# A change to a kernel

A Trainium2 kernel in raw Bass. Each change is traced through the code before it is run; then its result is given, and at the end why.

## The inputs

From the reference program:

~~~python
kernel_name = 'mk_hybrid_d1_jaxref_r8_fc9cd8'
~~~

The reference program's inputs, by name, type and shape:

~~~text
L0_attn_a_x: float32 [1, 1024, 256]
L0_attn_a_wq: float32 [2048, 256]
L0_attn_a_wk: float32 [512, 256]
L0_attn_a_wv: float32 [512, 256]
L0_attn_a_wo: float32 [256, 2048]
L0_attn_b_in_proj_w: float32 [1156, 256]
L0_attn_b_conv_w: float32 [640, 4]
L0_attn_b_conv_b: float32 [640]
L0_attn_b_dt_bias: float32 [4]
L0_attn_b_A_log: float32 [4]
L0_attn_b_D: float32 [4]
L0_attn_b_norm_w: float32 [512]
L0_attn_b_out_proj_w: float32 [256, 512]
L0_ffn_gate_w: float32 [8, 256]
L0_ffn_w_up: float32 [704, 256]
L0_ffn_w_gate: float32 [704, 256]
L0_ffn_w_down: float32 [256, 704]
L0_ffn_up_A: float32 [8, 16, 256]
L0_ffn_up_B: float32 [8, 704, 16]
L0_ffn_gate_A: float32 [8, 16, 256]
L0_ffn_gate_B: float32 [8, 704, 16]
L0_ffn_down_A: float32 [8, 16, 704]
L0_ffn_down_B: float32 [8, 256, 16]
~~~

## The kernel

This version passes the check below. Parts that the changes do not touch are left out, as marked.

~~~python
from contextlib import ExitStack
import numpy as np
import concourse.bass as bass
from concourse import mybir
F32 = mybir.dt.float32
F32R = mybir.dt.float32r
BF16 = mybir.dt.bfloat16
U16 = mybir.dt.uint16
U32 = mybir.dt.uint32
ALU = mybir.AluOpType
ACT = mybir.ActivationFunctionType
AX = mybir.AxisListType
P = 128
T = 1024
# ... lines 15 to 17 left out
HALF = T // 2
# ... lines 19 to 23 left out
HEADS, KV, HD = 16, 4, 128
GROUP = HEADS // KV
SINK, WINDOW = 4, 32
QB, NB_Q = 30, 3
QT_LEN = QB * NB_Q
KB_WIN = QB + WINDOW
KBLK = SINK + KB_WIN
# ... lines 31 to 47 left out
ALPHA = 2.0
SLOTS = 2
INNER, NH, STATE, CONV = 512, 4, 64, 4
CB = 6
# ... lines 52 to 56 left out
PR_CW, PR_CB, PR_NW, PR_D, PR_DTB, PR_AL, PR_GW = 0, 24, 30, 34, 38, 42, 46
# ... lines 58 to 61 left out
PR_END = PR_WR + NT + SLOTS
# ... lines 63 to 77 left out
def build(nc, ins, out, phases=4):
    ctx = ExitStack()
    with ctx:
# ... lines 81 to 88 left out
        def at(name, shape, dt, offset):
            return nc.alloc_sbuf_tensor_at(name, shape, dt, offset=offset)
# ... lines 91 to 96 left out
        par = keep("params", [P, PR_END], F32)
# ... lines 98 to 110 left out
        A_PR = A_KW + -(-(W_SLOTS * NB_Q * KBLK * 4) // 32) * 32
        A_W = A_PR + -(-(3 * NB_Q * KBLK * 4) // 32) * 32 + 1056
# ... lines 113 to 122 left out
        PS = ctx.enter_context(nc.psum_tensor("psum", [P, 8, 512], F32))
        def bank(i):
            return PS[:, i, :]
# ... lines 126 to 146 left out
        def layer_norm(x_ready, xt_free, banks, banks_free):
# ... lines 148 to 160 left out
            def veps_dve(e, h):
                need(e, "aggr", HT * (h + 1))
                e.tensor_scalar(veps[:, HT * h:HT * h + HT], mv[:, HT * h:HT * h + HT, 1], LN_EPS, None,
                                ALU.add).then_inc(LN["veps"], 1)
# ... lines 165 to 183 left out
            def hi_act(e, h):
                for k in range(KB):
                    need(e, "tr", KB * h + k + 1)
                    e.activation(xT[:, HI, k, HALF * h:HALF * h + HALF], bank(banks[h][k]),
                                 ACT.Copy).then_inc(LN["hi"], 1)
# ... lines 189 to 210 left out
        def attention():
# ... lines 212 to 247 left out
            WQ = [loads.index(f"wq{g}") + 1 for g in range(KV)]
            WO = [loads.index(f"wo{g}") + 1 for g in range(KV)]
            def part(n, which):
                return parts[loads[n]][:, which].rearrange("p a b -> p (a b)")
# ... lines 252 to 265 left out
            assert len(y_tile) == KV * NT
# ... lines 267 to 272 left out
            def weight_free(e, n):
                name, g = loads[n][:2], n
                if name == "wq" and n >= WQ[2] - 1:
                    g = WQ.index(n + 1)
                    e.wait_ge(s_q, (g - 1) * 2 * GROUP)
                if name == "wo":
                    g = WO.index(n + 1)
# ... lines 280 to 287 left out
            def sync(e):
                for n, name in enumerate(loads):
# ... lines 290 to 297 left out
                    if n == 3:
                        e.dma_start(cb_bits[:, :], ins["cb"]).then_inc(s_cb, 16)
                        e.dma_start(par[:, :], ins["par"]).then_inc(s_par, 16)
                        e.dma_start(cf[:, P:], ins["cf"][:, P:]).then_inc(s_par, 16)
            def w_hi(e, n):
                e.wait_ge(s_raw[n % 4], 16 * (n // 4 + 1))
                weight_free(e, n)
                e.activation(part(n, HI), raw[:, n % 4, :], ACT.Copy).then_inc(s_wh, 1)
# ... lines 306 to 309 left out
            def wk_hi(e, pair):
                e.wait_ge(s_raw[0], 16)
                seg = slice(pair * 2 * HD, (pair + 1) * 2 * HD)
                e.activation(wk_hl[:, HI, :, seg], wk_raw[:, :, seg], ACT.Copy).then_inc(s_wh, 1)
# ... lines 314 to 325 left out
            def gather(e, copy, which, k):
                src = xT[:, which, k, :]
                copy(xg_hl[:, which, k, 0:NJ - 2, SINK:NKEY], f32(win(src, NJ - 2)))
                copy(xg_hl[:, which, k, NJ - 2, SINK:NKEY], f32(src[:, T - KWIN:T]))
                return copy(xg_hl[:, which, k, :, 0:SINK], f32(repeat(xT[:, which, k, 0:SINK], NJ - 1)))
            def pe(e):
# ... lines 332 to 334 left out
                def keys(g, h):
# ... lines 336 to 338 left out
                    for k in range(KB):
                        if g == 0:
                            ln["ready_part"](e, h, k)
                        m = three(e, bank(4 * (1 - h) + g), lambda w: wk_hl[:, w, k, g * HD:(g + 1) * HD],
                                  lambda w: xT[:, w, k, HALF * h:HALF * h + HALF], k == 0, k == KB - 1)
# ... lines 344 to 354 left out
                def queries(n):
                    g, h = n // (2 * GROUP), n % GROUP
                    half = n // GROUP % 2
# ... lines 358 to 360 left out
                    for k in range(KB):
                        m = three(e, bank(7 if n == Q_PAIR else 6), lambda w: wq_hl[:, g % 2, w, k, h * HD:(h + 1) * HD],
                                  lambda w: xT[:, w, k, HALF * half:HALF * half + HALF], k == 0, k == KB - 1)
# ... lines 364 to 366 left out
                def scores(u):
# ... lines 368 to 372 left out
                    e.wait_ge(s_qt, g * 2 * GROUP + (GROUP if Q0[j] + QN[j] <= HALF else 2 * GROUP))
# ... lines 374 to 377 left out
                    else:
                        w = windowed.index(u)
# ... lines 380 to 455 left out
            def act(e):
# ... lines 457 to 463 left out
                for k in range(KB):
                    gather(e, lambda o, i: e.activation(o, i, ACT.Copy), HI, k).then_inc(s_xg, 1)
                ln["ready"](e)
                for k in range(KB):
                    gather(e, lambda o, i: e.activation(o, i, ACT.Copy), LO, k).then_inc(s_xg, 1)
                def q_evac(n):
                    h, half, g = n % GROUP, n // GROUP % 2, n // (2 * GROUP)
                    e.wait_ge(s_q, n + 1)
                    if g and half == 0:
                        e.wait_ge(s_s, (g - 1) * NJ + 6)
                    if g and half == 1:
                        e.wait_ge(s_s, g * NJ)
                    e.activation(qT[:, HALF * half:HALF * half + HALF, h], bank(7 if n == Q_PAIR else 6), ACT.Copy,
                                 scale=float(HD) ** -0.5).then_inc(s_qt, 1)
# ... lines 478 to 489 left out
                for j in range(NJ):
                    e.wait_ge(s_v, j + 1)
                    e.activation(v_hl[0:NK[j], HI, j, :], bank(4 + j % 2)[0:NK[j], :], ACT.Copy).then_inc(s_vhi, 1)
# ... lines 493 to 498 left out
                e.activation(gw_hl[:, GW_PARTS:], ident[:, 0:GW_PAD - GW_PARTS], ACT.Copy, scale=0.0)
                e.activation(gw_parts[:, :, HI, :], par[:, PR_GW:PR_CS].rearrange("p (k n) -> p k n", k=KB),
                             ACT.Copy).then_inc(s_gwh, 1)
                def pT_hi(u):
# ... lines 503 to 506 left out
                    e.activation(pT_hl[0:nk, u % 2, HI, 0:n], bank(2 + u % 2)[0:nk, 0:n], ACT.Copy).then_inc(s_phi, 1)
                def oT_hi(u):
# ... lines 509 to 514 left out
                    e.activation(out_view(oT_hl[:, HI], j), out_psum(u, j), ACT.Copy).then_inc(s_ohi, 1)
# ... lines 516 to 528 left out
            def dve(e):
                def keys_out(g, h):
                    e.wait_ge(s_k, KV * h + g + 1)
                    e.tensor_copy(kT[:, g, HALF * h:HALF * h + HALF], bank(4 * (1 - h) + g)).then_inc(s_kev, 1)
# ... lines 533 to 558 left out
                def row_max(u):
# ... lines 560 to 569 left out
                    e.tensor_tensor(masked, bank(u % 2)[0:rows, 0:n].rearrange("p (n k) -> p n k", n=parts),
                                    (cb[0:rows, B_M0:B_M1] if j == 0 else cb[0:rows, B_M1:B_END])
                                    .rearrange("p (n k) -> p n k", n=parts), ALU.add).then_inc(s_mask, 1)
# ... lines 573 to 585 left out
                e.tensor_tensor(gw_parts[:, :, LO, :], par[:, PR_GW:PR_CS].rearrange("p (k n) -> p k n", k=KB),
# ... lines 587 to 597 left out
                def add(n):
# ... lines 599 to 601 left out
                    e.tensor_tensor(x[:, n % NT, :], bank(7)[:, 0:D], x[:, n % NT, :], ALU.add).then_inc(s_add, 1)
# ... lines 603 to 605 left out
                for i in range(STEPS):
                    if i == NU:
                        add(y_tile[i])
# ... lines 609 to 621 left out
                    if i in y_tile and i != NU:
                        add(y_tile[i])
# ... lines 624 to 692 left out
        f_near = at("ffn_w_raw", [P, F_NEAR], F32, A_W)
        f_far = at("ffn_w_raw_far", [P, F_END - F_NEAR], F32, A_Q + 16384)
        assert A_V + 2 * F_END * 4 <= A_W and 4 * F_NEAR <= 16384 and 4 * (F_END - F_NEAR) <= 16384
        F_EVENTS = dict(lg=2, lgt=2, lgr=2, lgc=2, m8=NT, ix=NT, ixf=2, hot=4, top_dve=7, top_pe=4, ex=SLOTS,
                        wb=4, wbc=4, u=4, uhi=4, ulo=4, mk=4, mk0=2, mk1=2, mk2=2, um=16,
                        da=4, dd0=4, dd=4, dh=4, dl=4, y=4, add=4)
        F_EVENTS |= dict(wrh=1, wr0=1, wr1=1)
        F_EVENTS |= dict(z=4, cx=4, mx=2)
        F_EVENTS |= {n: 2 * HB for n in "a b d sil0 sil1 t0 t1 ch0 ch1 mix mxh mxl".split()} | dict(chh=4 * HB, chl=4 * HB)
        FS = {n: sem(f"ffn_{n}") for n in F_EVENTS}
        TOP_DVE = {n: i + 1 for i, n in enumerate(("mt", "gm", "dg", "nmc", "rs", "wt", "wlo"))}
        TOP_PE = {n: i + 1 for i, n in enumerate(("mtT", "nm", "sum", "wT"))}
        def ffn(tag, first, before):
            um_hl = at(f"{tag}_um", [P, 2, SLOTS, 2, 2, HALF], F32R, A_Q)
# ... lines 707 to 710 left out
            us_hl = at(f"{tag}_us", [P, 2, 2, 2, HALF], F32R, U_CH + 8192)
            assert U_CH + 24576 <= 229344
            ch_hl = at(f"{tag}_ch_hl", [P, 2, SLOTS, 2, HALF], F32R, A_W)
            mix_hl = at(f"{tag}_mix_hl", [P, 2, 2, HALF], F32R, A_W + 16384)
            sil = at(f"{tag}_sil", [P, SLOTS, HALF], F32, A_W + 24576)
            tt = at(f"{tag}_t", [P, SLOTS, HALF], F32, A_W + 28672)
            lgT = at(f"{tag}_lgT", [GW_K, HALF], F32, A_W + 30720)
            ch = at(f"{tag}_ch", [P, 2, SLOTS, HALF], F32, U_CH)
            mix = at(f"{tag}_mix", [P, 2, HALF], F32, U_CH + 8192)
            dd = at(f"{tag}_dd", [P, 3, HALF], F32, U_CH + 12288)
            d_hl = at(f"{tag}_d_hl", [P, 2, HALF], F32R, U_CH + 18432)
            wr = at(f"{tag}_weight_rows", [P, P], F32R, A_W + 16384)[:, :]
            w_rep = at(f"{tag}_weights_repeated", [P, P], F32, A_W + 16896)[:, :]
            slot_rows = at(f"{tag}_slot_rows", [P, SLOTS, P], F32R, A_W + 17408)
            wr_rhs = at(f"{tag}_weight_rows_rhs", [P, 2, HT, P], F32R, A_W + 20480)
# ... lines 726 to 741 left out
            def upA(which, w, k):
                o = (F_UPA, F_GTA)[which] + k * P
# ... lines 744 to 751 left out
            def w_hi(e, n):
                e.wait_ge(s_fraw[n], 16)
                e.activation(w_hl[:, HI, piece(n)], raw(n), ACT.Copy).then_inc(s_fwh, 1)
# ... lines 755 to 758 left out
            def half(h):
                return slice(HALF * h, HALF * h + HALF)
# ... lines 761 to 770 left out
            def logits(e, h):
                ln["ready"](e, h)
                e.wait_ge(s_gwl, 1)
                for k in range(KB):
                    for w in (HI, LO):
                        m = e.matmul(bank((1, 6)[h]), gw_hl[:, k * GW_K:k * GW_K + P], xT[:, w, k, half(h)],
# ... lines 777 to 787 left out
            def top(e, h):
                seg = slice(32 * h, 32 * h + 32)
                need(e, "lgr", h + 1)
                e.tensor_reduce(lg[:, seg].rearrange("p (t n) -> p t n", t=HT),
                                bank((1, 6)[h])[:, 0:HT * GW_K].rearrange("p (t w n) -> p t n w", t=HT, w=2),
                                AX.X, ALU.add).then_inc(FS["lgc"], 1)
# ... lines 794 to 805 left out
            def lora_a(e, h, parts=(0, 1)):
# ... lines 807 to 812 left out
                for which in parts:
                    for k in range(KB):
                        m = three(e, bank(4 + which), lambda w: upA(which, w, k),
                                  lambda w: xT[:, w, k, half(h)], k == 0, k == KB - 1)
                    m.then_inc(FS["u"], 1)
            MASK_BANK = ((4, 5), (3, 3))
            LORA_COLS = (slice(0, HALF // 2), slice(HALF // 2, HALF))
            MASK_STEP = HB - 2
            ORDER = list(range(HB)) + [0, 1, 2, HB - 1] + list(range(3, HB - 1))
            PACKED = [i for i in range(N) if ORDER[i] == HB - 1]
            assert len(ORDER) == N and PACKED[0] == MASK_STEP + 1
# ... lines 824 to 835 left out
            def to_bank(i, which):
                return bank(i % 2 if i in PACKED else 2 * which + i % 2)
            def base_x(e, i, parts=(0, 1)):
# ... lines 839 to 844 left out
                for which in parts[:1] if b == HB - 1 else parts:
                    if i >= 2:
                        need(e, "t1" if which or i - 2 in PACKED else "sil1", i - 1)
                    for k in range(KB):
                        three(e, bank(2 * which + i % 2), lambda w: blk(w, b, (FB_UP, FB_GT)[which] + k * P),
                              lambda w: xT[:, w, k, half(h)], k == 0, k == KB - 1)
            def base_lora(e, i):
# ... lines 852 to 854 left out
                for which in range(2):
                    m = three(e, to_bank(i, which), lambda w: blk(w, b, (FB_UPB, FB_GTB)[which]),
                              lambda w: um_hl[:, h, 0, which, w, :], False, True, skip_group_check=True)
                m.then_inc(FS["a"], 1)
            def pe(e):
                def second(i):
# ... lines 861 to 864 left out
                    for which in range(2):
                        if i % HB == 0 and which:
                            need(e, "um", 8 * h + 8)
                        m = three(e, to_bank(i, which), lambda w: blk(w, b, (FB_UPB, FB_GTB)[which]),
                                  lambda w: um_hl[:, h, 1, which, w, :], False, True, skip_group_check=True)
# ... lines 870 to 899 left out
                def down(i):
# ... lines 901 to 924 left out
                    for t in range(HT):
                        if h == 1 and opens and t % 2 == 0:
                            need(e, "add", t // 2 + 1)
# ... lines 928 to 970 left out
            def act(e):
                def split(*pieces):
                    if first:
                        for n in pieces:
                            w_hi(e, n)
                def a_hi(h, parts=(0, 1)):
                    for which in parts:
                        need(e, "u", 2 * h + which + 1)
                        e.activation(us_hl[:, h, which, HI, :], bank(4 + which), ACT.Copy,
                                     scale=ALPHA).then_inc(FS["uhi"], 1)
                def mask_out(h, s):
                    need(e, "mk", 2 * h + s + 1)
                    e.activation(mT[:, s, half(h)], bank(MASK_BANK[h][s]), ACT.Copy).then_inc(FS[("mk0", "mk1")[s]], 1)
                if first:
                    before["kv_done"](e)
                split(0, 1, 2)
# ... lines 987 to 990 left out
                e.activation(lgT[:, :], bank(6)[0:GW_K, :], ACT.Copy).then_inc(FS["lgt"], 1)
# ... lines 992 to 994 left out
                split(3)
                for n in range(SLOTS):
                    e.activation(slot_rows[:, n, :], ones, ACT.Copy, scale=par[:, WR_SLOT + n:WR_SLOT + n + 1])
# ... lines 998 to 1002 left out
                def silu(i, s):
                    need(e, "ab"[s], i + 1)
                    if i >= 1:
                        need(e, f"t{s}", i)
                    packed = i in PACKED
                    rows, at_rows = (slice(0, REST), slice(REST, P)) if packed else (slice(0, P), slice(0, P))
                    e.activation(sil[at_rows, s, :], bank(i % 2)[rows, :], ACT.Silu).then_inc(FS[f"sil{s}"], 1)
# ... lines 1010 to 1012 left out
                e.activation(wr, bank(7)[:, 2 * P:3 * P], ACT.Copy).then_inc(FS["wrh"], 1)
                silu(0, 0)
                need(e, "top_dve", TOP_DVE["wlo"])
                for t in range(HT):
                    m = e.activation(wr_rhs[:, 0, t, :], f32(wr), ACT.Copy, scale=par[:, WR_HALF + t:WR_HALF + t + 1])
                m.then_inc(FS["wr0"], 1)
                def weights_out(h):
                    for s in range(SLOTS):
                        need(e, "wb", 2 * h + s + 1)
                        e.activation(wb[:, s, half(h)], bank(wb_bank(h, s)), ACT.Copy).then_inc(FS["wbc"], 1)
                silu(0, 1)
                weights_out(0)
                def hi_slot(i, s):
# ... lines 1026 to 1028 left out
                    e.activation(ch_hl[:, i % 2, s, HI, :], ch[:, i % 2, s, :], ACT.Copy).then_inc(FS["chh"], 1)
                def hi_parts(i):
# ... lines 1031 to 1038 left out
                    e.activation(mix_hl[:, i % 2, HI, :], mix[:, i % 2, :], ACT.Copy).then_inc(FS["mxh"], 1)
                def lora_hi(h):
                    for n, cols in enumerate(LORA_COLS):
# ... lines 1042 to 1044 left out
                        e.activation(d_hl[:, HI, cols], dd[:, 2, cols], ACT.Copy).then_inc(FS["dh"], 1)
                for i in range(N + 1):
# ... lines 1047 to 1050 left out
                    if 1 <= i < N:
                        silu(i, 0)
                    if i == 1:
                        split(4)
                    if i >= 2:
                        silu(i - 1, 1)
# ... lines 1057 to 1062 left out
                    if i == 1:
                        split(5)
                    if i == 2:
                        split(6, 7)
                    if i == MASK_STEP and first:
                        e.wait_ge(s_fwl, HB + 1)
                        stacked = slice(F_BLK + (HB - 1) * FB + FB_DN, F_BLK + HB * FB)
                        e.activation(w_hl[0:REST, HI, stacked], f32(w_hl[0:REST, LO, stacked]),
                                     ACT.Copy).then_inc(s_fwx, 1)
# ... lines 1072 to 1079 left out
            def dve(e):
                def split(*pieces):
                    if first:
                        for n in pieces:
                            w_lo(e, n)
# ... lines 1085 to 1090 left out
                def a_lo(h, parts=(0, 1)):
                    for which in parts:
                        need(e, "uhi", 2 * h + which + 1)
                        e.scalar_tensor_tensor(out=us_hl[:, h, which, LO, :], in0=bank(4 + which), scalar=ALPHA,
                                               in1=f32(us_hl[:, h, which, HI, :]), op0=ALU.mult,
                                               op1=ALU.subtract).then_inc(FS["ulo"], 1)
                def mask_diff(h):
                    need(e, "mk0", h + 1)
                    need(e, "mk1", h + 1)
                    e.tensor_tensor(mT[:, 2, half(h)], mT[:, 1, half(h)], mT[:, 0, half(h)],
# ... lines 1101 to 1109 left out
                def masked(h, *parts):
                    for n in parts:
                        s, which, w = n // 4, n // 2 % 2, n % 2
# ... lines 1113 to 1117 left out
                        e.tensor_tensor(um_hl[:, h, s, which, w, :], f32(us_hl[:, h, which, w, :]),
                                        mT[:, (0, 2)[s], half(h)], ALU.mult).then_inc(FS["um"], 1)
# ... lines 1120 to 1123 left out
                split(2)
# ... lines 1125 to 1152 left out
                e.scalar_tensor_tensor(out=wr, in0=f32(wr), scalar=par[:, CS_LO:CS_LO + 1], in1=bank(7)[:, 2 * P:3 * P],
                                       op0=ALU.mult, op1=ALU.add).then_inc(FS["top_dve"], 1)
                gated(0, 0)
                masked(0, 6, 7)
                split(3)
                gated(0, 1)
                def slot(i, s):
# ... lines 1160 to 1169 left out
                    if i - 2 in PACKED:
                        need(e, "cx", 2 * PACKED.index(i - 2) + s + 1)
                    e.tensor_tensor(ch[:, i % 2, s, :], tt[:, s, :], wb[:, s, half(h)], ALU.mult).then_inc(FS[f"ch{s}"], 1)
                def mixed(i):
# ... lines 1174 to 1177 left out
                    if i - 2 in PACKED:
                        need(e, "mx", PACKED.index(i - 2) + 1)
                    e.tensor_tensor(mix[:, i % 2, :], ch[:, i % 2, 0, :], ch[:, i % 2, 1, :], ALU.add).then_inc(FS["mix"], 1)
# ... lines 1181 to 1193 left out
                def lora_mask(h):
                    if h:
                        need(e, "dl", 2 * h)
                    for s in range(SLOTS):
                        need(e, "da", 2 * h + s + 1)
                        e.scalar_tensor_tensor(out=dd[:, s, :], in0=bank(6 + s), scalar=ALPHA, in1=mT[:, s, half(h)],
                                               op0=ALU.mult, op1=ALU.mult).then_inc(FS["dd0"], 1)
                    need(e, "dd0", 2 * (h + 1))
                    for cols in LORA_COLS:
                        e.tensor_tensor(dd[:, 2, cols], dd[:, 0, cols], dd[:, 1, cols], ALU.add).then_inc(FS["dd"], 1)
# ... lines 1204 to 1209 left out
                def add(h, *banks):
                    for b in banks:
                        need(e, "y", 2 * h + b + 1)
                        t = HT * h + 2 * b
                        e.tensor_tensor(x[:, t:t + 2, :], bank(4 + b).rearrange("p (t n) -> p t n", t=2),
                                        x[:, t:t + 2, :], ALU.add).then_inc(FS["add"], 1)
                for i in range(N + 1):
# ... lines 1217 to 1233 left out
                    if i == HB + 2:
                        add(0, 0)
                        gated(i - 1, 1)
                        add(0, 1)
# ... lines 1238 to 1251 left out
                    if 1 <= i <= 4:
                        split(i + 3)
# ... lines 1254 to 1265 left out
                add(1, 0, 1)
            def pool(e):
                ln["rstd"](e, 1)
                need(e, "top_dve", TOP_DVE["wlo"])
                for t in range(HT):
                    m = e.tensor_scalar(wr_rhs[:, 1, t, :], f32(wr), par[:, WR_HALF + HT + t:WR_HALF + HT + t + 1], None,
# ... lines 1272 to 1299 left out
            phase.update(sync=sync, pe=pe, act=act, dve=dve, pool=pool, split0=split0,
# ... lines 1301 to 1303 left out
                         x_ready=lambda e, t: need(e, "add", t // 2 + 1),
                         xt_free=lambda e, h: need(e, "a", HB * (h + 1)),
                         free=lambda e: need(e, "add", 4),
# ... lines 1307 to 1310 left out
        def mixer(before):
# ... lines 1312 to 1314 left out
            assert M_CUTS[1] == W0 and M_CUTS[2] - M_CUTS[1] == M_CUTS[3] - M_CUTS[2] == 2 * W0
# ... lines 1316 to 1319 left out
            assert 4 * M_END <= 14336
            sd = at("ssd_small", [P, 13 * 32], F32, GAP + 4096)
            assert GAP + 4096 + 13 * 128 <= A_W
            zs = at("silu_z", [P, NH, T], F32, A_W + 8192)
            dt_in = at("dt_in", [P, T], F32, A_W + 24576)
            cb_pre = at("conv_cb", [P, T], F32, A_W + 28672)
# ... lines 1326 to 1328 left out
            halo = small[:, 0:CB * (CONV - 1)].rearrange("p (b k) -> p b k", b=CB)
            parts = small[:, 64:64 + CB * (CONV - 1)].rearrange("p (b k) -> p b k", b=CB)
            carry = small[:, 32:32 + CB * (CONV - 1)].rearrange("p (b k) -> p b k", b=CB)
            V, AV, E1, TWO, RATIO, SQ, SERIES, R1, SP, DT, DA, RL = (sd[:, 32 * i:32 * i + 32] for i in range(12))
            AN, VE, RI = sm[:, 0:4], sm[:, 8:16], sm[:, 16:24]
            slots = ([A_Q + 2048 * i for i in range(7)] + [A_Q + 16384 + 2048 * i for i in range(8)]
                     + [A_W + 2048 * i for i in range(4)] + [A_W + 24576, A_W + 26624, A_W + 28672])
# ... lines 1336 to 1342 left out
            mask_r = at("mask_f32r", [P, NH, P], F32R, A_Q + 73728)[:, :, :]
            g2s = at("gated_sq_sum", [P, 2, P], F32, A_Q + 8192)
            ident_r = at("ident_f32r", [P, P], F32R, A_Q + 9216)[:, :]
            rhs_col = at("cumsum_rhs_col", [P, NH, P], F32R, A_Q + 10240)[:, :, :]
            Lm_at, xdd_at = slots[0:2], slots[4:6]
            Lm, xd, xdd, wt = (pair(n) for n in ("decay", "x_dt", "x_dt_decay", "w_mix"))
            CONVS = [0] + list(range(2, CB))
            ce, st, gy = (pair(n) for n in ("c_exp", "state", "gated"))
            g2 = [at(f"gated_sq{n}", [P, NH, P], F32, slots.pop(0))[:, :, :] for n in range(2)]
            g_hi = at("g_hi", [P, NH, P], F32R, slots.pop(0))[:, :, :]
            g_lo = at("g_lo", [P, NH, P], F32R, slots.pop(0))[:, :, :]
            LAST = (NT - 2, NT - 1)
            g_last = {c: [at(f"g_hi_last{c % 2}", [P, NH, P], F32R, xdd_at[c % 2])[:, :, :],
# ... lines 1356 to 1361 stand in the diff
            assert A_Q + 81408 <= 229344
            TAPS = CONV - 1
# ... lines 1364 to 1370 stand in the diff
            phase = {"next": {}}
            upto = cf[:, C_UPTO:C_UPTO + P]
            DT_DONE = 15
            LOG_SERIES = (2.00000001, 0.66666322, 0.40024595, 0.27965158, 0.28157778)
            NB = CB + NH
            order = ([(b, 0) for b in (0, 1, 6, 7, 8, 9, 2, 3, 4, 5)]
                     + [(b, 1) for b in (1, 0, 2, 3, 4, 5, 6, 7, 8, 9)])
            IN_BANK = [0, 2, 1, 3, 6, 1, 2, 4, 5, 0, 6, 1, 3, 2, 4, 5, 6, 7, 6, 7]
            is_conv = lambda b: b != 1 and b < CB
# ... lines 1380 to 1396 stand in the diff
                return slice(M_CUTS[n], M_CUTS[n + 1])
            def w_part(b, which, k):
                if b < 2:
                    return w0[which][:, (b * KB + k) * P:(b * KB + k + 1) * P]
                w, o = (wc_hl, 2) if b < CB else (wz_hl, CB)
                return w[:, which, ((b - o) * KB + k) * P:((b - o) * KB + k + 1) * P]
            W_ORDER = ("0", "out", "z", "c")
            WL_ORDER = ("out", "0", "dt", "z", "c")
            def w_hi0(e):
                e.wait_ge(S["raw"], 16 * 4)
                e.activation(w0[HI], m_raw[:, piece(0)], ACT.Copy).then_inc(S["wh"], 1)
            def w_lo0(e):
                e.wait_ge(S["wh"], W_ORDER.index("0") + 1)
                e.tensor_tensor(w0[LO], m_raw[:, piece(0)], f32(w0[HI]), ALU.subtract).then_inc(S["wl"], 1)
                e.wait_ge(S["wl"], WL_ORDER.index("0") + 1)
                second = lambda w: w0[w][:, KB * P:2 * KB * P].rearrange("p (k n) -> p k n", k=KB)[:, :, NH:DT_ROWS]
                e.tensor_copy(second(HI), f32(second(LO))).then_inc(S["wl"], 1)
            def w_hi_out(e):
                for h in range(NH):
                    o = M_OUT + h * D
                    m = e.activation(w_out[HI][:, h * D:(h + 1) * D], m_raw[:, o:o + D], ACT.Copy,
                                     scale=par[:, PR_NW + h:PR_NW + h + 1])
                m.then_inc(S["wh"], 1)
            def w_lo_out(e):
                e.wait_ge(S["wh"], W_ORDER.index("out") + 1)
                for h in range(NH):
                    o = M_OUT + h * D
                    m = e.scalar_tensor_tensor(out=w_out[LO][:, h * D:(h + 1) * D], in0=m_raw[:, o:o + D],
                                               scalar=par[:, PR_NW + h:PR_NW + h + 1],
                                               in1=f32(w_out[HI][:, h * D:(h + 1) * D]), op0=ALU.mult, op1=ALU.subtract)
                m.then_inc(S["wl"], 1)
            def w_hi_in(e):
                before["um1_done"](e)
                e.activation(wz_hl[:, HI, :], m_raw[:, piece(2)], ACT.Copy).then_inc(S["wh"], 1)
                e.activation(wc_hl[:, HI, :], m_raw[:, piece(1)], ACT.Copy).then_inc(S["wh"], 1)
            def w_lo_z(e):
                e.wait_ge(S["wh"], W_ORDER.index("z") + 1)
                e.tensor_tensor(wz_hl[:, LO, :], m_raw[:, piece(2)], f32(wz_hl[:, HI, :]),
                                ALU.subtract).then_inc(S["wl"], 1)
            def w_lo_conv(e):
                e.wait_ge(S["wh"], W_ORDER.index("c") + 1)
                e.tensor_tensor(wc_hl[:, LO, :], m_raw[:, piece(1)], f32(wc_hl[:, HI, :]),
                                ALU.subtract).then_inc(S["wl"], 1)
            def in_proj(e, n):
                b, h = order[n]
                e.wait_ge(S["wl"], WL_ORDER.index("0" if b < 2 else "c" if b < CB else "z") + 1)
                former = [m for m in range(n) if IN_BANK[m] == IN_BANK[n]]
                if former:
                    bank_taken(e, former[-1])
                if b == 1:
                    e.wait_ge(S["wl"], WL_ORDER.index("dt") + 1)
                    for k in range(KB):
                        for w in (HI, LO):
                            m = e.matmul(bank(IN_BANK[n]), w_part(b, HI, k), xT[:, w, k, half(h)],
                                         start=k == 0 and w == HI, stop=k == KB - 1 and w == LO)
                else:
                    for k in range(KB):
                        m = three(e, bank(IN_BANK[n]), lambda w: w_part(b, w, k), lambda w: xT[:, w, k, half(h)],
# ... lines 1455 to 1464 left out
            def half(h):
                return slice(HALF * h, HALF * h + HALF)
# ... lines 1467 to 1472 left out
            def pe(e):
# ... lines 1474 to 1491 left out
                conv_done(e, 4)
# ... lines 1493 to 1499 left out
                def decays(c):
                    e.wait_ge(S["sel"], c + 1)
                    if c == 0:
# ... lines 1503 to 1505 left out
                        conv_done(e, 5)
# ... lines 1507 to 1513 left out
                    if c == 0:
                        conv_done(e, 7)
                        e.wait_ge(S["sl"], NC // 2)
                        e.wait_ge(S["bcz"], 1)
                    else:
                        e.wait_ge(S["bt"], c)
# ... lines 1520 to 1526 left out
                    if c == 0:
                        e.wait_ge(S["ipz"], len(others))
                        conv_done(e, NC - 1)
                        keep_busy(4, 6)
                        e.wait_ge(S["sl"], NC)
# ... lines 1532 to 1534 left out
                def outputs(c):
# ... lines 1536 to 1548 left out
                    if c < NT - 1:
                        e.wait_ge(S["xdd"], c + 1)
                        e.wait_ge(S["bt"], c + 1)
                        e.matmul(bank(5), btok[:, c % 2, :], xdd[c % 2].rearrange("p h l -> p (h l)"),
                                 start=True, stop=True).then_inc(S["St"], 1)
                def project(c):
                    if c == 0:
                        e.wait_ge(S["wl"], WL_ORDER.index("out") + 1)
                    if c >= 2:
                        e.wait_ge(S["fin"], c - 1)
                    folded = c in FOLDED
                    if folded:
                        e.wait_ge(S["gs"], FOLDED.index(c) + 1)
# ... lines 1562 to 1573 left out
                    m.then_inc(S["O"], 1)
# ... lines 1575 to 1579 left out
                    if i == NT + 1:
                        early(phase, "tr0", e)
                    if 1 <= i <= NT:
                        outputs(i - 1)
                for stage in ("logits0", "lora_a0", "logits_tr0", "base_x0"):
                    early(phase, stage, e)
            def act(e):
                def last_tap(n):
                    b, h = order[n]
                    e.wait_ge(S["ip"], n + 1)
                    if n == 0:
                        before["tt_done"](e)
                    if h == 0:
                        e.activation(halo[:, b, :], bank(IN_BANK[n])[:, HALF - TAPS:HALF], ACT.Copy)
# ... lines 1594 to 1599 stand in the diff
                    e.activation(dt_in[0:DT_ROWS, half(h)], bank(IN_BANK[n])[0:DT_ROWS, :], ACT.Copy).then_inc(S["ipz"], 1)
                def silu_z(n):
                    b, h = order[n]
                    e.wait_ge(S["ip"], n + 1)
                    e.activation(zs[:, b - CB, half(h)], bank(IN_BANK[n]), ACT.Silu).then_inc(S["ipz"], 1)
                def silu(i):
                    b, h = order[convs[i]]
                    conv_done(e, i)
                    if h:
                        e.wait_ge(S["join"], CONVS.index(b) + 1)
                    if b == 0:
                        e.wait_ge(S["bcz"], 1)
                        for n, rows in enumerate((slice(STATE, P), slice(0, STATE))):
                            m = e.activation(bcT[0:STATE, n, half(h)], cb_pre[rows, half(h)], ACT.Silu)
                        m.then_inc(S["sl"], 1)
# ... lines 1615 to 1631 stand in the diff
                e.activation(E1, AV, ACT.Exp, scale=-1.0).then_inc(S["dt_act"], 1)
                last_tap(12)
                silu(2)
                last_tap(13)
                silu(3)
                last_tap(14)
                last_tap(15)
                silu_z(16)
                silu(4)
                silu_z(17)
                silu(5)
                silu_z(18)
                silu(6)
                silu_z(19)
                for i in range(7, NC):
                    silu(i)
                for i in range(NT + 2):
                    c = i
                    if c < NT:
# ... lines 1651 to 1658 left out
                        e.activation(btok[:, c % 2, :], bank(2)[:, P:2 * P], ACT.Copy).then_inc(S["bt"], 1)
# ... lines 1660 to 1665 left out
                        for h in range(NH):
                            m = e.activation(xd[c % 2][:, h, :], bank(3)[:, tile(h)], ACT.Copy,
                                             scale=DT[:, c * NH + h:c * NH + h + 1])
# ... lines 1669 to 1672 left out
                    if 2 <= i <= NT - 1:
# ... lines 1674 to 1677 left out
                        for h in range(NH):
                            m = e.activation(st_t[:, h, :], st[c % 2][:, h, :], ACT.Copy,
                                             scale=DA[:, c * NH + h:c * NH + h + 1])
                        m.then_inc(S["st1"], 1)
                    if i in (0, HT - 1):
                        h = i // (HT - 1)
                        e.activation(xsD[:, NH - 1, half(h)], xs[:, NH - 1, half(h)], ACT.Copy,
                                     scale=par[:, PR_D + NH - 1:PR_D + NH]).then_inc(S["xda"], 1)
                    if i >= 2:
# ... lines 1687 to 1690 left out
                        elif c:
                            e.wait_ge(S["O"], c)
                        e.activation(g_part(c, HI), gy[c % 2], ACT.Copy).then_inc(S["ghi"], 1)
                        if c >= 2:
                            e.wait_ge(S["ss"], c - 1)
                        e.activation(g2[c % 2], gy[c % 2], ACT.Square).then_inc(S["g2"], 1)
                early(phase, "hi0", e)
            def dve(e):
                ln["stats"](e, *range(HT, NT))
                ln["veps"](e, 1)
                emitted = iter(CV_ORDER)
                def conv(*taps):
                    for i, d in taps:
                        assert next(emitted) == (i, d)
                        b, h = order[convs[i]]
# ... lines 1706 to 1721 stand in the diff
                e.wait_ge(S["dt_dve"], 1)
                e.tensor_tensor(t3(V), t3(V), repeat(par[:, PR_DTB:PR_DTB + NH], NT), ALU.add).then_inc(S["dt_dve"], 1)
# ... lines 1724 to 1730 stand in the diff
                e.wait_ge(S["cs"], 1)
                e.tensor_copy(cm, bank(0)[:, 0:P]).then_inc(S["cm"], 1)
                e.wait_ge(S["cm"], 1)
                e.scalar_tensor_tensor(out=cm, in0=f32(cm), scalar=par[:, CS_LO:CS_LO + 1], in1=bank(0)[:, 0:P],
                                       op0=ALU.mult, op1=ALU.add).then_inc(S["cm"], 1)
                e.tensor_copy(DA, bank(0)[:, P:P + NT * NH]).then_inc(S["cm"], 1)
                conv((6, 3), (7, 2), (8, 1), (7, 3), (8, 2), (9, 1), (8, 3), (9, 2), (9, 3))
                def mean_square(c):
                    e.wait_ge(S["O"], c + 1)
                    e.tensor_scalar(VE[:, c:c + 1], bank(6 + c % 2)[:, D:D + 1], 1.0 / INNER, 1e-5, ALU.mult,
                                    ALU.add).then_inc(S["ve"], 1)
                def mix(c):
                    if c >= 2:
                        e.wait_ge(S["Y"], c - 1)
                    e.wait_ge(S["bt"], c + 1)
# ... lines 1746 to 1750 left out
                def final(c):
                    e.wait_ge(S["ri"], c + 1)
                    e.scalar_tensor_tensor(out=x[:, c, :], in0=bank(6 + c % 2)[:, 0:D], scalar=RI[:, c:c + 1],
                                           in1=x[:, c, :], op0=ALU.mult, op1=ALU.add).then_inc(S["fin"], 1)
                def split(c):
                    e.wait_ge(S["ghi"], c + 1)
                    if c in LAST:
                        e.wait_ge(S["xdd"], c)
                    e.tensor_tensor(g_part(c, LO), gy[c % 2], f32(g_part(c, HI)), ALU.subtract).then_inc(S["glo"], 1)
                    if c in FOLDED:
                        e.wait_ge(S["g2"], c + 1)
                        if c >= 2:
                            e.wait_ge(S["ss"], c - 1)
                        e.tensor_reduce(g2s[:, c % 2, :], g2[c % 2].rearrange("p h l -> p l h"), AX.X,
                                        ALU.add).then_inc(S["gs"], 1)
                def new_state(c):
                    new = st[(c + 1) % 2]
                    e.wait_ge(S["St"], c + 1)
                    add = bank(5).rearrange("p (h l) -> p h l", h=NH)
                    if c:
                        e.wait_ge(S["st1"], c)
                        e.wait_ge(S["Y"], c)
                        e.tensor_tensor(new, add, st_t, ALU.add).then_inc(S["st"], 1)
                    else:
                        e.tensor_copy(new, add).then_inc(S["st"], 1)
                def with_skip(c):
# ... lines 1777 to 1782 left out
                    e.tensor_tensor(gy[c % 2], bank(4).rearrange("p (h l) -> p h l", h=NH), xsD[:, :, tile(c)],
                                    ALU.add).then_inc(S["y"], 1)
                for i in range(NT - 1):
# ... lines 1786 to 1791 left out
                    if i >= 2:
                        split(i - 2)
# ... lines 1794 to 1800 left out
                split(NT - 3)
# ... lines 1802 to 1806 left out
                split(NT - 2)
# ... lines 1808 to 1812 left out
                early(phase, "norm0", e, (1, 2, 3))
                split(NT - 1)
                mean_square(NT - 2)
                early(phase, "lo0", e)
                early(phase, "stats", e, NT - 3)
                final(NT - 2)
                early(phase, "stats", e, NT - 2)
                mean_square(NT - 1)
                final(NT - 1)
                early(phase, "stats", e, NT - 1)
                early(phase, "logits_copy0", e)
            t3 = lambda a: a.rearrange("p (t h) -> p t h", h=NH)
            def pool(e):
                before["free"](e)
# ... lines 1827 to 1833 stand in the diff
                    e.tensor_tensor(carry[:, tiles, :], halo[:, tiles, :], tap(0, TAPS), ALU.mult)
                    e.tensor_tensor(parts[:, tiles, 0:2], halo[:, tiles, 1:3], tap(1, 2), ALU.mult)
                    e.tensor_tensor(parts[:, tiles, 2:3], halo[:, tiles, 2:3], tap(2, 1), ALU.mult).then_inc(S["part"], 1)
                    e.wait_ge(S["part"], 3 * n + 1)
                    e.tensor_tensor(carry[:, tiles, 0:2], carry[:, tiles, 0:2], parts[:, tiles, 0:2],
                                    ALU.add).then_inc(S["part"], 1)
# ... lines 1840 to 1846 stand in the diff
                    n = b - 2
                    e.wait_ge(S["sl"], i + 1)
                    e.tensor_scalar(xsD[:, n, half(h)], xs[:, n, half(h)], par[:, PR_D + n:PR_D + n + 1], None,
                                    ALU.mult).then_inc(S["xd"], 1)
                done = [0]
                def step(i):
                    i.then_inc(S["dt_pool"], 1)
                    done[0] += 1
                    e.wait_ge(S["dt_pool"], done[0])
                def join(i):
                    b, h = order[convs[NC // 2 + i]]
                    out = dst(b)[:, HALF:HALF + TAPS]
                    conv_done(e, NC // 2 + i)
                    e.wait_ge(S["part"], 3 if b == 0 else 6)
                    e.tensor_tensor(out, out, carry[:, b, :], ALU.add).then_inc(S["join"], 1)
# ... lines 1862 to 1864 left out
                step(e.tensor_scalar(TWO, E1, 2.0, None, ALU.add))
# ... lines 1866 to 1869 left out
                step(e.tensor_scalar(SERIES, SQ, LOG_SERIES[4], LOG_SERIES[3], ALU.mult, ALU.add))
                for term in LOG_SERIES[2::-1]:
                    step(e.tensor_tensor(SERIES, SERIES, SQ, ALU.mult))
                    step(e.tensor_scalar(SERIES, SERIES, term, None, ALU.add))
                step(e.tensor_tensor(SP, SERIES, RATIO, ALU.mult))
                step(e.tensor_tensor(DT, SP, RL, ALU.add))
# ... lines 1876 to 1882 left out
                e.tensor_scalar(mask_r, repeat(upto, NH), -1.0, -MASKED, ALU.add, ALU.mult).then_inc(S["mb"], 1)
                join(0)
                e.wait_ge(S["cm"], 2)
                for h in range(NH):
                    m = e.tensor_scalar(rhs_cs[:, h, :], f32(cm), par[:, CS_RA + h:CS_RA + h + 1],
                                        par[:, CS_RB + h:CS_RB + h + 1], ALU.mult, ALU.add)
                m.then_inc(S["rhs"], 1)
                def select(c):
                    if c >= 2:
                        e.wait_ge(S["de"], c - 1)
                    e.tensor_scalar(sel[:, c % 2, :], f32(cm), par[:, CS_LA + c:CS_LA + c + 1],
                                    par[:, CS_LB + c:CS_LB + c + 1], ALU.mult, ALU.add).then_inc(S["sel"], 1)
                select(0)
                e.wait_ge(S["rhs"], 1)
                e.tensor_scalar(rhs_col, f32(rhs_cs), par[:, CS_FIRST:CS_FIRST + 1], None, ALU.mult).then_inc(S["rhs"], 1)
# ... lines 1898 to 1903 left out
                def inverse_rms(c):
                    e.wait_ge(S["ve"], c + 1)
                    e.tensor_tensor(RI[:, c:c + 1], VE[:, c:c + 1], minus_half[:, 0:1], ALU.pow).then_inc(S["ri"], 1)
# ... lines 1907 to 1909 left out
                for c in range(NT - 1):
# ... lines 1911 to 1919 left out
                    if c < NH - 1:
                        make_xd(NC // 2 + 1 + c)
# ... lines 1922 to 1934 left out
            def banks_free2(e):
                e.wait_ge(S["ce"], NT)
                e.wait_ge(S["bt"], NT)
# ... lines 1938 to 1941 left out
            phase.update(sync=sync, pe=pe, act=act, dve=dve, pool=pool, spare=5, banks_free=banks_free,
                         banks_free2=banks_free2, us_free=lambda e: e.wait_ge(S["y"], NT),
                         x_ready=lambda e, t: e.wait_ge(S["fin"], t + 1),
                         xt_free=lambda e, h: e.wait_ge(S["ip"], 2 * NB),
                         free=lambda e: e.wait_ge(S["fin"], NT))
# ... lines 1947 to 1959 left out
        def _(e):
# ... lines 1961 to 1964 left out
            last = chain[-1]
            for t in range(0, NT, 2):
                last["x_ready"](e, t + 1)
# ... lines 1968 to 2014 left out
def pack(i):
# ... lines 2016 to 2026 left out
    def behind(w, ax):
        full, rest = np.split(w, [HID - REST], ax)
# ... lines 2029 to 2040 left out
    B, C = slice(INNER, INNER + STATE), slice(INNER + STATE, INNER + 2 * STATE)
    fill = lambda w: np.concatenate([w, np.zeros((P - w.shape[0],) + w.shape[1:], f)])
    order = lambda w, dt: np.concatenate([w[C], w[B], fill(np.concatenate([dt, dt])), w[:INNER]])
    cw, cbias = order(a["attn_b_conv_w"], np.zeros((0, CONV), f)), order(a["attn_b_conv_b"], np.zeros(0, f))
    row = lambda v: np.broadcast_to(v[None, :], (P, v.shape[0]))
    par = [cw.reshape(CB, P, CONV).transpose(1, 0, 2), cbias.reshape(CB, P).T,
# ... lines 2047 to 2049 left out
    return {
        "x": a["attn_a_x"].reshape(T, D), "cf": cf, "cb": cb,
        "par": np.concatenate([flat(np.ascontiguousarray(p)) for p in par], 1),
# ... lines 2053 to 2056 left out
        "ssd": np.concatenate([flat(kmaj(np.concatenate([order(xbc, dt), z])).reshape(P, KB, -1, P).transpose(0, 2, 1, 3)), flat(kmaj(a["attn_b_out_proj_w"]))], 1),
# ... lines 2058 to 2069 left out
~~~

## The check

Each version is built for the chip and then run in the instruction-level simulator with its race detector on. The run must end, and the outputs must be finite and agree with the reference within bounds. A version can fail by a data race, a semaphore race, a deadlock, NaN or inf, wrong values, a read of memory that it has not written, or a refusal by the build. The simulator fills memory that was never written with NaN and refuses most reads of bytes that still belong to an earlier tile.

## Change 1, to the kernel above

~~~diff
--- before.py
+++ after.py
@@ -1356,6 +1356,8 @@
                           at(f"g_lo_last{c % 2}", [P, NH, P], F32R, Lm_at[(c + 1) % 2])[:, :, :]] for c in LAST}
             def g_part(c, w):
                 return g_last[c][w] if c in LAST else (g_hi, g_lo)[w]
+            FAR = (0, 1)
+            far = at("far_tap", [P, len(FAR), HALF], F32, A_W)
             st_t = at("state_decayed", [P, NH, P], F32, A_W + 30720)[:, :, :]
             assert not slots
             btok = at("b_tok", [P, 2, P], F32, A_Q + 80384)
@@ -1364,7 +1366,7 @@
             FOLDED = range(1, NT - 3)
             dst = lambda b: cb_pre[:, :] if b == 0 else xs[:, b - 2, :]
             names = ("xda cs cm rhs mb sel gs da raw wh wl bcz ip tap ipz part join cv sl xd dt dt_dve dt_pool dt_act de L G xt X xdd wt ce Y St st1 st y g ghi glo g2 ss "
-                     "ve ri O fin bt").split()
+                     "ve ri O fin bt gt").split()
             S = {n: sem(f"ssd_{n}") for n in names}
             ln = layer_norm(before["x_ready"], before["xt_free"], ((0, 2), (1, 3)),
                             lambda e, h: before["banks_free"](e) if h == 0 else e.wait_ge(S["ipz"], 5))
@@ -1380,17 +1382,27 @@
             convs = [n for n, (b, h) in enumerate(order) if is_conv(b)]
             others = [n for n, (b, h) in enumerate(order) if not is_conv(b)]
             NC = len(convs)
-            CV_ORDER = [(0, 1), (0, 2), (0, 3), (1, 1), (1, 2), (1, 3), (2, 1), (3, 1), (2, 2), (3, 2), (2, 3), (3, 3),
+            TAP_ORDER = [(0, "near"), (0, "far"), (1, "near"), (1, "far")] + [(i, "near") for i in range(2, NC)]
+            CV_ORDER = [(0, 1), (0, 2), (1, 1), (1, 2), (2, 1), (2, 2), (2, 3), (3, 1), (3, 2), (3, 3),
                         (4, 1), (4, 2), (5, 1), (4, 3), (5, 2), (6, 1), (5, 3), (6, 2), (7, 1), (6, 3), (7, 2), (8, 1),
                         (7, 3), (8, 2), (9, 1), (8, 3), (9, 2), (9, 3)]
-            assert len(CV_ORDER) == TAPS * NC
+            assert len(CV_ORDER) == TAPS * NC - len(FAR) and len(TAP_ORDER) == NC + len(FAR)
+            def tap_at(i, which="near"):
+                return TAP_ORDER.index((i, which)) + 1
             def cv_at(i, tap):
                 return CV_ORDER.index((i, tap)) + 1
+            def conv_read(e, i):
+                if i in FAR:
+                    e.wait_ge(S["tap"], tap_at(i, "far"))
+                e.wait_ge(S["cv"], cv_at(i, TAPS - 1 if i in FAR else TAPS))
             def conv_done(e, i):
-                e.wait_ge(S["cv"], cv_at(i, TAPS))
+                if i in FAR:
+                    e.wait_ge(S["gt"], FAR.index(i) + 1)
+                else:
+                    conv_read(e, i)
             def bank_taken(e, n):
                 if n in convs:
-                    conv_done(e, convs.index(n))
+                    conv_read(e, convs.index(n))
                 else:
                     e.wait_ge(S["ipz"], others.index(n) + 1)
             def piece(n):
@@ -1594,6 +1606,11 @@
                     tap = PR_CW + CONV * b + CONV - 1
                     e.activation(dst(b)[:, half(h)], bank(IN_BANK[n]), ACT.Identity, scale=par[:, tap:tap + 1],
                                  bias=par[:, PR_CB + b:PR_CB + b + 1]).then_inc(S["tap"], 1)
+                def far_tap(i):
+                    b, h = order[convs[i]]
+                    tap = PR_CW + CONV * b + CONV - 1 - TAPS
+                    e.activation(far[:, FAR.index(i), :], bank(IN_BANK[convs[i]]), ACT.Copy,
+                                 scale=par[:, tap:tap + 1]).then_inc(S["tap"], 1)
                 def dt_copy(n):
                     b, h = order[n]
                     e.wait_ge(S["ip"], n + 1)
@@ -1615,17 +1632,19 @@
                         return
                     e.activation(dst(b)[:, half(h)], dst(b)[:, half(h)], ACT.Silu).then_inc(S["sl"], 1)
                 last_tap(0)
+                far_tap(0)
                 dt_copy(1)
                 for n in range(2, 6):
                     silu_z(n)
                 last_tap(6)
+                far_tap(1)
                 last_tap(7)
                 ln["hi"](e, 1)
                 silu(0)
                 last_tap(8)
                 last_tap(9)
+                dt_copy(10)
                 silu(1)
-                dt_copy(10)
                 e.activation(AN, par[:, PR_AL:PR_AL + NH], ACT.Exp).then_inc(S["dt_act"], 1)
                 last_tap(11)
                 e.wait_ge(S["dt_dve"], 3)
@@ -1706,16 +1725,16 @@
                         src = bank(IN_BANK[convs[i]])
                         out = dst(b)[:, half(h)]
                         tap = par[:, PR_CW + CONV * b + CONV - 1 - d:PR_CW + CONV * b + CONV - d]
-                        e.wait_ge(S["tap"], i + 1)
+                        e.wait_ge(S["tap"], tap_at(i))
                         if d > 1:
                             e.wait_ge(S["cv"], cv_at(i, d - 1))
                         e.scalar_tensor_tensor(out=out[:, d:HALF], in0=src[:, 0:HALF - d], scalar=tap,
                                                in1=out[:, d:HALF], op0=ALU.mult, op1=ALU.add).then_inc(S["cv"], 1)
                 conv((0, 1), (0, 2))
                 ln["norm"](e, 1)
-                conv((0, 3), (1, 1), (1, 2))
+                conv((1, 1), (1, 2), (2, 1))
                 ln["lo"](e, 1)
-                conv((1, 3), (2, 1), (3, 1), (2, 2), (3, 2), (2, 3), (3, 3))
+                conv((2, 2), (2, 3), (3, 1), (3, 2), (3, 3))
                 e.wait_ge(S["dt"], 1)
                 e.tensor_reduce(t3(V), bank(7)[:, 0:NT * DT_ROWS].rearrange("p (t w h) -> p t h w", t=NT, w=2),
                                 AX.X, ALU.add).then_inc(S["dt_dve"], 1)
@@ -1724,7 +1743,7 @@
                 e.wait_ge(S["dt_dve"], 2)
                 e.scalar_tensor_tensor(out=AV, in0=V, scalar=-1.0, in1=V, op0=ALU.mult,
                                        op1=ALU.max).then_inc(S["dt_dve"], 1)
-                conv((4, 1), )
+                conv((4, 1))
                 e.wait_ge(S["dt_pool"], 2)
                 e.reciprocal(R1, TWO).then_inc(S["dt_dve"], 1)
                 conv((4, 2), (5, 1), (4, 3), (5, 2), (6, 1), (5, 3), (6, 2), (7, 1))
@@ -1827,7 +1846,7 @@
                 e.memset(bcT[:, :, :], 0.0).then_inc(S["bcz"], 1)
                 ln["rstd"](e, 1)
                 def carries(n, tiles, last):
-                    e.wait_ge(S["tap"], last + 1)
+                    e.wait_ge(S["tap"], tap_at(last))
                     b0, nb = tiles.start, tiles.stop - tiles.start
                     taps = par[:, PR_CW + CONV * b0:PR_CW + CONV * (b0 + nb)].rearrange("p (b k) -> p b k", b=nb)
                     tap = lambda k, wide: taps[:, :, k:k + 1].broadcast_to([P, nb, wide])
@@ -1840,7 +1859,14 @@
                     e.wait_ge(S["part"], 3 * n + 2)
                     e.tensor_tensor(carry[:, tiles, 0:1], carry[:, tiles, 0:1], parts[:, tiles, 2:3],
                                     ALU.add).then_inc(S["part"], 1)
+                def far_add(i):
+                    b, h = order[convs[i]]
+                    out = dst(b)[:, half(h)][:, TAPS:HALF]
+                    conv_read(e, i)
+                    e.tensor_tensor(out, far[:, FAR.index(i), 0:HALF - TAPS], out, ALU.add).then_inc(S["gt"], 1)
                 carries(0, slice(0, 1), 0)
+                far_add(0)
+                far_add(1)
                 carries(1, slice(2, CB), NC // 2 - 1)
                 def make_xd(i):
                     b, h = order[convs[i]]
~~~

### Trace

1. The diff, hunk by hunk.
- Hunk 1 adds `FAR = (0, 1)` and `far`, [128, 2, 512] F32, 4096 bytes per partition at A_W.
- Hunk 2 adds the semaphore `gt`.
- Hunk 3 adds `TAP_ORDER` and `tap_at`, drops (0,3) and (1,3) from `CV_ORDER`, and splits `conv_done` into `conv_read` (bank consumed) and `conv_done` (result complete).
- Hunk 4 adds `far_tap` on ScalarE: a PSUM bank to `far`, incrementing `tap`.
- Hunk 5 places `far_tap(0)` after `last_tap(0)` and `far_tap(1)` after `last_tap(6)`, and moves `dt_copy(10)` before `silu(1)`.
- Hunk 6 changes the VectorE wait to `tap_at(i)` and regroups the conv calls.
- Hunk 7 turns `conv((4, 1), )` into `conv((4, 1))`.
- Hunks 8 and 9 retarget the wait in `carries` and add `far_add(0)` and `far_add(1)` on GpSimd.

2. Are the counts right? `order` gives convs = 0, 6, 7, 8, 9, 11, 12, 13, 14, 15, so NC = 10. `CV_ORDER` must hold 3*10 - 2 = 28 entries: the printed lines hold 10, 12 and 6, which is 28. `TAP_ORDER` holds 4 + 8 = 12, which is NC + 2. Both asserts hold.

ScalarE's calls are last_tap(0), far_tap(0), last_tap(6), far_tap(1), last_tap(7), and so on. They give tap values 1, 2, 3, 4, 5, matching `tap_at`. For `carries(1, ..., 4)`, tap_at(4) = 7 is last_tap(9), which comes after every halo copy.

3. Does VectorE emit in `CV_ORDER`? The calls are (0,1),(0,2); (1,1),(1,2),(2,1); (2,2),(2,3),(3,1),(3,2),(3,3); then (4,1). That equals the list, so `next(emitted)` agrees. `conv((4, 1))` passes one tuple as one vararg, exactly as the form with a trailing comma does.

4. Is the arithmetic right? Tap d=3 used column `PR_CW + CONV*b + 0`. `far_tap` uses CONV - 1 - TAPS = 0, the same column. `far_add` adds `far[.., 0:509]` into `out[3:512]`, as the removed instruction did with `src[:, 0:HALF - d]`. Only the summation order changes slightly. The values hold.

5. Can the new waits close a cycle? `silu(0)` waits gt >= 1. GpSimd reaches `far_add(0)` after `ln["rstd"](e, 1)` and `carries(0)`, and it needs tap 2 and cv 2, both early. `silu(1)` waits gt >= 2, which needs tap 4 and (1,2). VectorE issues (1,2) after `ln["norm"](e, 1)`, which can use the rstd that GpSimd has already produced.

(2,1) sits before `ln["lo"]` and needs tap 5. That is last_tap(7), issued before `ln["hi"](e, 1)`. `dt_copy(10)` needs in_proj(10), whose bank 6 was last used by n=4 (silu_z). It needs the split halves of xT, and neither depends on `silu(1)`. in_proj(9) reuses bank 0 and waits `conv_read(0)`: tap 2 and cv 2. No cycle appears in the printed lines.

6. Who owns the bytes at A_W? Earlier, `ch_hl` sits at A_W, and its even half covers A_W to A_W+8192. Its TensorE reads belong to the previous phase. `far_tap(0)` follows `last_tap(0)`, which waits ip >= 1 and `tt_done`. If in_proj(0) is issued after the last `down` in TensorE's queue, the PSUM page of the Trainium skill states that matmuls start and complete in program order, and the reads are finished. Lines 1474 to 1491 and the early hooks are left out, so the placement of in_proj(0) is not visible.

Later the `slots` entries at A_W are reused. Their owners, such as `st` and `gy`, are written in the main loop, after ScalarE has passed `silu(1)` and hence gt >= 2. No fault shows here.

7. Are the operands legal? `far_tap` is a ScalarE Copy from PSUM to SBUF with a [P, 1] scale, like the existing `xd` copy. `far_add` runs on GpSimd with three SBUF operands: `far`, `out` and `out`. Nothing on GpSimd touches PSUM.

`far_add` waits through `conv_read` on both ScalarE's far write and VectorE's last write to `out`. `silu` waits on gt. SBUF ordering around `dst(b)` therefore closes.

8. Who reads the PSUM bank while `far_tap` reads it? This is a new access to a bank that VectorE also reads. The ScalarE sequence is:
`e.activation(dst(b)[:, half(h)], bank(IN_BANK[n]), ACT.Identity, ...).then_inc(S["tap"], 1)`
and then, with no wait,
`e.activation(far[:, FAR.index(i), :], bank(IN_BANK[convs[i]]), ACT.Copy, ...)`.

For i=0 both read bank 0, all 128 partitions. In VectorE's `conv((0, 1), (0, 2))`, (0, 1) waits only `e.wait_ge(S["tap"], tap_at(i))` = 1, then reads `src[:, 0:HALF - d]` of the same bank 0. The value 1 is reached when the Identity completes, and ScalarE can begin `far_tap(0)` with no wait. Tap 2 is awaited only by `conv_read`, on TensorE and GpSimd and not on VectorE's conv. ScalarE in turn does not wait on cv before `far_tap`.

9. Could something else order them? For i=0, VectorE first runs `ln["stats"]` for the second half and `ln["veps"]`, which may delay (0,1) past `far_tap(0)`; that is timing, not an order.

For i=1 the bank is IN_BANK[6] = 2. `far_tap(1)` follows `last_tap(6)`, while (1,1) waits tap >= tap_at(1) = 3, the value `last_tap(6)` itself posts. (1,2) follows after cv. Again there is no edge either way. Before the change, ScalarE's halo copy and Identity on a bank both came before the increment that VectorE awaited, so the two engines never shared it.

10. Are two reads a fault? The PSUM page of the Trainium skill says that any two engines on the same bank and quadrant at once raise `PSUM_COLLISION`, ScalarE read against VectorE read included, and that the readers mostly get wrong data. The passing code gives matching evidence: `mix(c)` on VectorE waits `S["bt"]`, which is posted by ScalarE's read of `bank(2)[:, P:2 * P]`. So step 8 is a real unordered conflict, provided the detector counts read pairs.

11. Does `bank_taken` cover reuse? in_proj(9) on bank 0 waits tap 2 and cv 2, so TensorE's overwrite is ordered after both readers. For bank 2, any in_proj after n=6 also waits `conv_read(1)`: tap 4 and (1,2). The writer side is closed; only the pair of readers is open.

12. Weighing. Counts, formula, waits against deadlock and SBUF ordering close in the printed lines. What remains is the pair `far_tap(0)` against conv (0,1) on bank 0, and `far_tap(1)` against (1,1) on bank 2: two engines on one bank with nothing ordering them. The expected first failure is a PSUM bank conflict reported as a data race. The main doubt is whether read against read is counted.

Verdict before the run: it fails with a data race (chance of passing: 30 in 100).

### Result

The version failed with a data race.

~~~text
PsumBankConflict: PSUM bank conflict (core 0): DVE READ(psum) and the earlier Activation READ(psum) both use PSUM bank 0, partitions 0-31, and nothing orders them: the earlier instruction is Activation instruction #408 and engine DVE is only synchronized with Activation instructions through #407.
Prior Instruction I-4832 : ACT Activation out=[dt.float32@far_tap_143_set:[[1024, 128], [1, 512]]] in=[dt.float32@psum_set:[[4096, 128], [1, 512]], 0, dt.float32@params_52_set:[[98, 128], [1, 1]], 0] func=ActivationFunctionType.Copy  update:S[ssd_tap]++1
Current Instruction I-6682 : DVE TensorScalarPtr wait:S[ssd_tap]>=1 out=[dt.float32@conv_cb_109_set+1:[[1024, 128], [1, 511]]] in=[dt.float32@psum_set:[[4096, 128], [1, 511]], dt.float32@params_52_set+2:[[98, 128], [1, 1]], dt.float32@conv_cb_109_set+1:[[1024, 128], [1, 511]]] op0=AluOpType.mult reverse0=False op1=AluOpType.add reverse1=False apply_transpose=False is_tensor_scalar_addr=False is_scalar_tensor_tensor=True is_tensor_tensor_scan=False negate_second_output=False  update:S[ssd_cv]++1
~~~

## Trying a fix

Steps 8 to 10 found this: I-4832 is `far_tap(0)` reading PSUM bank 0, I-6682 is conv (0, 1), whose wait `ssd_tap` >= 1 covers only Activation #407. `far_tap(1)` against (1, 1) on bank 2 has the same gap; VectorE must await the far value for both.

~~~diff
--- before.py
+++ after.py
@@ -1726,5 +1726,5 @@
                         out = dst(b)[:, half(h)]
                         tap = par[:, PR_CW + CONV * b + CONV - 1 - d:PR_CW + CONV * b + CONV - d]
-                        e.wait_ge(S["tap"], tap_at(i))
+                        e.wait_ge(S["tap"], tap_at(i, "far" if i in FAR else "near"))
                         if d > 1:
                             e.wait_ge(S["cv"], cv_at(i, d - 1))
~~~

VectorE now waits for tap 2 before (0, 1) and tap 4 before (1, 1), so both ScalarE reads of a bank end before VectorE reads it. Each `far_tap` directly follows its `last_tap` and waits for nothing itself, so no cycle arises, and no count or space changes. The remaining risk is a hidden fault over the bytes of `far` at `A_W`, whose earlier and later owners are partly left out. Chance of passing: 83 in 100.

The patched version passed the check.

The pass confirms that having VectorE await the far value closes the pair on bank 0, and nothing further was reported for bank 2; the patched version was not run on a chip. The patch cures the fault. It gives up only the overlap of the far read with conv (0, 1) or (1, 1), which the bank rule forbids; both far taps stay on ScalarE. The `tap` wait in `conv_read` is now implied by its `cv` wait. The text before this run speaks of both ScalarE reads of a bank, but there are three: both taps have `h == 0`, so the halo copy reads the bank first. The awaited far value covers all three.

## Why change 1 failed

The deciding rule is on the PSUM page of the Trainium skill: two engines on one bank and quadrant collide, ScalarE read against VectorE read included, so two reads need an order as well. In the passing kernel `last_tap` made ScalarE's last read of the bank before the increment that VectorE awaited. On a chip, overlapping reads would raise `PSUM_COLLISION` and mostly return wrong data. Whether these two overlap in time was not run.

The trace in hindsight. The forecast was right, by the real cause, which steps 8 to 10 found.

One remark in step 4 is false: the summation order does not change, since the far tap is still added last, after d = 1 and d = 2, as (0,3) and (1,3) were. This does not touch the verdict. Recounted and right: 28 and 12 entries, `tap_at(4)` = 7, `tap_at(1)` = 3, banks 0 and 2.

Step 10's "matching evidence" from `mix(c)` rests on left-out lines, since the operands of `mix` are not printed; the skill page carries the point alone. Step 6 admits that the placement of in_proj(0) is unseen.

The result settles the doubt whether two reads are counted. The second pair, `far_tap(1)` against (1,1) on bank 2, is not named by the message; the patched version orders it with the same line.

To carry over. When a second read of a PSUM bank is added on one engine after the increment that another engine awaits before reading that bank, check that the two reads are ordered wherever they share a bank and quadrant: either the awaited count covers the new read, or the new read waits for the other engine's read. Two reads from different engines collide there when they overlap in time.
